# A change to a kernel

A Trainium2 kernel in raw Bass. Each change is traced through the code before it is run; then its result is given, and at the end why.

## The inputs

The reference program's inputs, by name, type and shape:

~~~text
x: float32 [1250, 512]
src: int32 [20000]
dst: int32 [20000]
L0_gnn_W: float32 [512, 512]
L0_gnn_a: float32 [1024, 1]
L0_gnn_base_w: float32 [512, 512]
L0_gnn_spline_w: float32 [512, 512, 8]
L1_gnn_W: float32 [3, 512, 512]
L1_gnn_b: float32 [3, 512]
L1_gnn_gamma: float32 [3, 512]
L1_gnn_beta: float32 [3, 512]
~~~

## The kernel

This version passes the check below. Parts that the changes do not touch are left out, as marked.

~~~python
from contextlib import ExitStack
import concourse.bass as bass
from concourse import mybir
F32 = mybir.dt.float32
F32R = mybir.dt.float32r
F16 = mybir.dt.float16
I32 = mybir.dt.int32
ALU = mybir.AluOpType
ACT = mybir.ActivationFunctionType
AX = mybir.AxisListType.X
P = 128
N = 1250
D = 512
E = 20000
LAYERS = 3
NT = -(-N // P)
NP = NT * P
DC = D // P
NG = 3
G = 418
NGP = NG * G
TAIL = N - (NT - 1) * P
LASTG = N - (NG - 1) * G
SUB = 16
STEPS = NP // SUB
WIN = 4
GRP = 4
GROUPS = STEPS // GRP
VIS = GRP * WIN
MOV = NT * SUB
CP = 80
CHUNKS = 2 * CP
SLOTS = STEPS * WIN
EP = CHUNKS * P
NO_NODE = 4096
FAN = 4
BUFS = 3
SPAN = 256
LOTS = CHUNKS // VIS
SPL = 8
KB = SPL + 1
BLK = DC * D
INV_STEP = 2.5
LEAK = 0.2
EPS = 1e-5
PAIR = 2
UNITS = KB * DC // PAIR
HALVES = DC // PAIR
TWINS = SPL // 2
TURNS = TWINS * HALVES
RING = 6
EARLY = 2
YB = 4
EARLY_SQUARES = (6, 8, 11)
LATE_SQUARES = (1, 3, 5, 7)
LASTS = 3
MASKS = 6
PARTS = (0, P, 2 * P, G - P)
DEN_AT = 480
BOUND = 1.02
FIRST_HALF = 16
SETS = ((0, 4), (4, 7), (7, 10))
LATE = 8
LATE_TURN = (0, 0, 1, 1, 2, 3, 4, 4, 5, 6)
def build(nc, x, xT, src_flat, dst_flat, WT, a_c, wk, gwT, gvec, outT):
    c16_dram = nc.dram_tensor("c16_scratch", (P, NT, NP), F16, kind="Internal").ap()
    x1_dram = nc.dram_tensor("x1_scratch", (D, N), F32, kind="Internal").ap()
    with ExitStack() as ctx:
        def sem(name):
            return ctx.enter_context(nc.semaphore(name))
        base = 16512
        used = {}
        def at(name, col, shape, dt):
            size = 1
            for s in shape:
                size *= s
            size = size * (2 if dt == F16 else 4)
            used[name] = (col, col + -(-size // 4))
            return nc.alloc_sbuf_tensor_at(name, [P, *shape], dt, offset=base + 4 * col)
        Z1, Z2, Z3, Z4, Z5 = 0, 12800, 31232, 36352, 50432
        CT = at("CT", Z1, [NT, NP], F16)
        C16 = at("C16", Z1 + 6400, [NT, NP], F16)
        Wt = at("Wt", Z1, [DC, D], F32)
        AB = at("AB", Z1 + 2048, [2 * DC, P], F32)
        JSQ = at("JSQ", Z1 + 3072, [BLK], F16)
        JST = at("JST", Z1 + 4096, [2, D], F16)
        XT = at("XT", Z1, [DC, NGP], F32)
        CF = at("CF", Z1, [NT, NP], F32R)
# ... lines 89 to 91 left out
        GWH = at("GWH", Z2, [DC, D], F32R)
        XH = at("XH", Z2 + 2048, [DC, NP], F32R)
        XL = at("XL", Z2 + 7168, [DC, NP], F32R)
        C9 = at("C9", Z2 + 12288, [NP], F16)
        GWf = at("GWf", Z4 + 11520, [DC, D], F32)
        GWL = at("GWL", Z2 + 16384, [DC, D], F32R)
        XR = at("XR", Z2, [DC, NGP], F32)
        hx = at("hx", Z3, [NT, D], F32)
        EX = at("EX", Z1 + 11424, [3, G], F32)
        AGG = at("AGG", Z3, [DC, NGP], F32)
        Z = at("Z", Z3, [DC, NGP], F32)
        hH = at("hH", Z4, [NT, D], F16)
        hL = at("hL", Z4 + 2560, [NT, D], F16)
        OR = at("OR", Z4 + 5120, [BUFS, VIS, P], F16)
        OM = at("OM", Z4 + 8192, [BUFS, VIS, MOV], F16)
        drise = at("drise", Z4 + 12032, [2, P], F32)
        jrise = at("jrise", Z4 + 12288, [2, P], F32)
        MSK = at("MSK", Z4 + 5120, [MASKS, NP], F16)
        JHs = [at("JH0", Z4 + 8960, [NT, D], F16), at("JH1", Z4 + 2560, [NT, D], F16)]
        SCR = at("SCR", Z4 + 8960, [2, NP], F16)
        AL12 = at("AL12", Z4 + 5120, [NG - 1, NT, G], F16)
        AL0 = at("AL0", Z4 + 9304, [NT, G], F16)
        JSQ3 = at("JSQ3", Z1 + 6400, [BLK], F16)
        PQ = at("PQ", Z4 + 11520, [2, NP], F32)
        UC = PAIR * G
        kx = at("kx", Z4, [7, UC], F32)
        kr, ka, kb = kx[:, 0:3, :], kx[:, 3:5, :], kx[:, 5:7, :]
        ks2 = [at("ks0", Z1 + 11424, [UC], F32), at("ks1", Z4 + 5856, [UC], F32)]
        kh2 = at("kh", Z4 + 6696, [2, 2, UC], F16)
        kh = [kh2[:, 0, :, :], kh2[:, 1, :, :]]
        km = at("km", Z4 + 8368, [UC], F16)
        BHL = at("BHL", Z1 + 6400, [RING, 2, PAIR, G], F16)
        sq2 = at("sq2", Z4, [2, DC, G], F32)
        lnx = at("lnx", Z4 + 2 * DC * G, [2, G], F32)
        lnp = at("lnp", Z4 + 2 * DC * G + 840, [G], F32)
# ... lines 127 to 129 left out
        YH = at("YH", Z4, [NT, D], F32R)
        YL = at("YL", Z4 + 5120, [NT, D], F32R)
        z5 = [Z5]
        def small(name, shape, dt=F32):
            h = at(name, z5[0], shape, dt)
            z5[0] = -(-used[name][1] // 8) * 8
            return h
# ... lines 137 to 152 left out
        st = small("st", [2, NT])
        mx = small("mx", [6, NT])
        tb = small("tb", [2])
# ... lines 156 to 163 left out
        RDN = small("RDN", [G])
        RDC = small("RDC", [NG, len(PARTS)])
# ... lines 166 to 182 left out
        BF = at("BF", Z4 + 4936, [2, STEPS + 1], F16)
# ... lines 184 to 188 left out
        bank = ctx.enter_context(nc.psum_tensor("bank", [P, 8, 512], F32))
        LNQ = [lnq[:, :], lnq1[:, :]]
# ... lines 191 to 208 left out
        rwin_set = sem("rwin_set")
        rises_set = sem("rises_set")
        rises_done = sem("rises_done")
        ctl_set = sem("ctl_set")
        onehots = sem("onehots")
        g_onehots = sem("g_onehots")
        g_onehots_used = sem("g_onehots_used")
        g_keys = sem("g_keys")
        g_kcur = sem("g_kcur")
        g_copied = sem("g_copied")
        sub_counted = sem("sub_counted")
        sub_copied = sem("sub_copied")
        a_in = sem("a_in")
        ab_set = sem("ab_set")
        t_bound = sem("t_bound")
        tposed = sem("tposed")
        tposed_out = sem("tposed_out")
        squares = sem("squares")
        degs_done = sem("degs_done")
        degs_out = sem("degs_out")
        ln_rowstd = sem("ln_rowstd")
        dvb_set = sem("dvb_set")
        dvc_set = sem("dvc_set")
        ln_inv = sem("ln_inv")
        ln_added = sem("ln_added")
        ln_sqadded = sem("ln_sqadded")
        dv_spread = sem("dv_spread")
        ln_std = sem("ln_std")
        bn_var = sem("bn_var")
        bn_std = sem("bn_std")
        wa_spread = sem("wa_spread")
        ln_rows = sem("ln_rows")
        h_rows = sem("h_rows")
# ... lines 242 to 307 left out
        def each(ap, n):
            return bass.AP(ap.tensor, ap.offset, [ap.ap[0], [0, n], ap.ap[1]])
        def rows_of(row, n):
            return bass.AP(row.tensor, row.offset, [row.ap[0], [0, n], [FAN, row.ap[1][1] // FAN], [1, FAN]])
        def fanned(index, n):
            return bass.AP(index.tensor, index.offset, [index.ap[0], index.ap[1], [0, n // FAN], [1, FAN]])
        def down(col):
            return bass.AP(col.tensor, col.offset, [col.ap[0], [0, P]])
        def fours(onehot):
            return onehot.rearrange("p k (a b) -> p k a b", b=FAN)
        def low_weights(g):
            return AL0 if g == 0 else AL12[:, g - 1, :, :]
        def att_bank(g, k):
            return (3, 4, 3)[g] if k == 0 else 4 * ((g + 1) % 2) + k - 1
        def pq_bank(i):
            return 0 if i == 2 else 6
        def twin(n):
            return n // TURNS, TWINS - 1 - n % TURNS // HALVES, n % HALVES
        def weights(u):
            return WK0[:, u, :, :] if u < 2 else WKh[:, u - 2, :, :]
        def raw_weights(u):
            return WKf[:, u // 2, u % 2 * (BLK // 2):(u % 2 + 1) * (BLK // 2)]
        def ks(i):
            return ks2[i % 2]
        def silu_item(g, h):
            return g * HALVES + h + (2 * TURNS if g == NG - 1 else 0)
        def turn_item(n):
            return 2 * HALVES + n + (HALVES if n >= 2 * TURNS else 0)
        def silu_unit(g, h):
            return g * HALVES + h + (4 * TURNS if g == NG - 1 else 0)
        def turn_unit(n):
            return 2 * HALVES + 2 * n + (HALVES if n >= 2 * TURNS else 0)
        def wide(ap, m):
            return bass.AP(ap.tensor, ap.offset, [ap.ap[0], ap.ap[1], [0, m]])
        block = ctx.enter_context(nc.Block())
        @block.sync
        def _(sp):
# ... lines 345 to 349 left out
            sp.wait_ge(pads_set, 1)
            sp.dma_start(hx[:, 0:NT - 1, :], x[0:(NT - 1) * P, :].rearrange("(t p) d -> p t d", p=P)).then_inc(x_in, 16)
            sp.dma_start(hx[0:TAIL, NT - 1, :], x[(NT - 1) * P:N, :]).then_inc(x_in, 16)
            sp.dma_start(Wt[:, :, :], WT.rearrange("(c p) d -> p c d", p=P)).then_inc(att_in, 16)
            for i in range(KB):
# ... lines 355 to 358 left out
            sp.dma_start(gpar[:, :, :, :], gvec).then_inc(gpar_in, 16)
            sp.wait_ge(sub_copied, GROUPS)
            sp.wait_ge(counts_final, 1)
            sp.dma_start(c16_dram, C16[:, :, :]).then_inc(c16_out, 16)
# ... lines 363 to 385 left out
        def _(pool):
            nc.gpsimd.memset(hx[:, NT - 1, :], 0.0).then_inc(pads_set, 1)
            nc.gpsimd.iota(thr[:, :], pattern=[[SUB, STEPS + 1]], base=0, channel_multiplier=0,
                           allow_small_or_imprecise_dtypes=True)
# ... lines 390 to 395 left out
            nc.gpsimd.iota(koff[:, :], pattern=[[MOV, STEPS]], base=0, channel_multiplier=0,
                           allow_small_or_imprecise_dtypes=True).then_inc(consts_set, 1)
            nc.gpsimd.memset(ident[:, :], 0.0)
            pool.drain()
            nc.gpsimd.affine_select(out=ident[:, :], in_=ident[:, :], compare_op=ALU.not_equal, fill=1.0, base=0,
                                    pattern=[[-1, P]], channel_multiplier=1)
            pool.drain()
            nc.gpsimd.tensor_copy(ident16[:, :], ident[:, :]).then_inc(consts_set, 1)
            pool.wait_ge(a_in, 16)
            nc.gpsimd.tensor_copy(AB[:, :, :], wide(acol[:, :], P)).then_inc(ab_set, 1)
            pool.wait_ge(counts_final, 1)
            pool.wait_ge(sub_copied, GROUPS)
            def feature_rest(t):
                pool.wait_ge(h_high, t + 1)
                nc.gpsimd.tensor_tensor(hL[:, t, :], hx[:, t, :], hH[:, t, :], ALU.subtract).then_inc(h_low, 1)
            pool.wait_ge(t_cols, 1)
            for t in range(NT):
                feature_rest(t)
            pool.wait_ge(agg_unit, (DC + 1) * NG)
            nc.gpsimd.memset(XT[:, :, N:NGP], 0.0).then_inc(xpad_set, 1)
            def split_weights(l):
                pool.wait_ge(gw_high, l + 1)
                nc.gpsimd.tensor_tensor(GWL[:, :, :], GWf[:, :, :], GWH[:, :, :].bitcast(F32), ALU.subtract
                                        ).then_inc(gw_low, 1)
            pool.wait_ge(wk_low, 2 * KB)
            split_weights(0)
            pool.wait_ge(k_used, NG * UNITS + RING)
            nc.gpsimd.memset(XH[:, :, NGP:NP].bitcast(F32), 0.0).then_inc(xpads_zero, 1)
            nc.gpsimd.memset(XL[:, :, NGP:NP].bitcast(F32), 0.0).then_inc(xpads_zero, 1)
            for t in range(NT):
                pool.wait_ge(cf_copied, t + 1)
                d = CF[:, t, t * P:(t + 1) * P]
                nc.gpsimd.tensor_tensor(d, d.bitcast(F32), ident[:, :], ALU.add).then_inc(cf_set, 1)
            for l in range(1, LAYERS):
                pool.wait_ge(y_done, NT * l)
                split_weights(l)
        @block.scalar
        def _(act):
            act.wait_ge(keys_done, 1)
            for k0, k1 in ((0, VIS), (VIS, SLOTS)):
                nc.scalar.copy(kwin[:, k0:k1, :], wide(bank[:, 5, k0:k1], FAN)).then_inc(kwin_set, 1)
            def copy_group(n):
                act.wait_ge(sub_counted, n + 1)
                src = bank[:, 2 * (n % 2):2 * (n % 2) + 2, :].rearrange("p b c -> p (b c)")
                src = src.rearrange("p (w c) -> p w c", w=GRP)[:, :, 0:MOV].rearrange("p w (j d) -> p j w d", d=SUB)
                dst = C16[:, :, n * GRP * SUB:(n + 1) * GRP * SUB].rearrange("p j (w d) -> p j w d", d=SUB)
                nc.scalar.copy(dst, src).then_inc(sub_copied, 1)
            def statistics(t):
                act.wait_ge(x_in, 32)
                for i in range(2):
                    nc.scalar.activation(JST[:, i, :], hx[:, t + i, :], ACT.Identity, accum_out=mv[:, 0, t + i:t + i + 1])
                act.drain()
                nc.scalar.mul(mv[:, 1, t:t + 2], mv[:, 0, t:t + 2], -1.0 / D)
                act.drain()
                for i in range(2):
                    nc.scalar.activation(JST[:, i, :], hx[:, t + i, :], ACT.Square, bias=mv[:, 1, t + i:t + i + 1],
                                         accum_out=mv[:, 2, t + i:t + i + 1])
                act.drain()
            def activations(t):
                act.wait_ge(ln_rows, 1)
                for i in (t, t + 1):
                    nc.scalar.activation(hx[:, i, :], hx[:, i, :], ACT.Relu, bias=lnr[:, 1, i:i + 1],
                                         scale=lnr[:, 0, i:i + 1]).then_inc(h_rows, 1)
            def rounded(t):
                act.wait_ge(h_rows, t + 1)
                nc.scalar.copy(hH[:, t, :], hx[:, t, :]).then_inc(h_high, 1)
            def sum_squares(i, out):
                act.wait_ge(wk_in, 16 * (i + 1))
                if i >= 1:
                    act.wait_ge(squares, i)
                nc.scalar.activation(out[:, :], WKf[:, i, :], ACT.Square, accum_out=wss[:, i:i + 1]).then_inc(squares, 1)
            for n in range(GROUPS):
                copy_group(n)
                if n in (1, 3, 5, 7, 9):
                    statistics(n - 1)
                if n == 10:
                    nc.scalar.activation(lnr[:, 0, :], mv[:, 2, :], ACT.Sqrt, bias=tiny[:, 1:2], scale=1.0 / D
                                         ).then_inc(ln_rowstd, 1)
                if n == 12:
                    act.wait_ge(wa_spread, 1)
                    nc.scalar.activation(JST[:, 0, :], bank[:, 7, :], ACT.Square, accum_out=tb[:, 0:1])
                    act.drain()
                    nc.scalar.activation(tb[:, 1:2], tb[:, 0:1], ACT.Sqrt, bias=tiny[:, 0:1], scale=BOUND * D
                                         ).then_inc(t_bound, 1)
                if 13 <= n < 13 + NT // 2:
                    activations(2 * (n - 13))
                if n >= 13 + NT // 2:
                    for t in range((n - 18) * 5, (n - 17) * 5):
                        rounded(t)
                if n in EARLY_SQUARES:
                    sum_squares(EARLY_SQUARES.index(n), JSQ)
            def transposed(t):
                for b in range(2):
                    act.wait_ge(tposed, 2 * t + b + 1)
                    nc.scalar.copy(CT[:, t, 5 * b * P:5 * (b + 1) * P], bank16[:, 4 + b, 0:5 * P]
                                   ).then_inc(tposed_out, 1)
            transposed(0)
            sum_squares(3, JSQ)
            sum_squares(4, JSQ)
            act.wait_ge(degs_done, 1)
            nc.scalar.activation(dvc[:, :], bank[:, 3, 0:NT], ACT.Sqrt, bias=1.0).then_inc(degs_out, 1)
            act.wait_ge(squares, 5)
            for t in range(1, NT):
                transposed(t)
            def attention_rows(i):
                t0, t1 = SETS[i]
                act.wait_ge(pq_spread, i + 1)
                nc.scalar.copy(PQ[:, 0, t0 * P:t1 * P], bank[:, pq_bank(i), 0:(t1 - t0) * P])
                nc.scalar.copy(PQ[:, 1, t0 * P:t1 * P], bank[:, pq_bank(i) + 1, 0:(t1 - t0) * P]).then_inc(pq_set, 1)
            nc.scalar.activation(mv[:, 0, 0:1], tiny[:, 0:1], ACT.Exp)
            attention_rows(0)
            act.wait_ge(dv_spread, 1)
            nc.scalar.copy(dvb[:, :], bank[:, 3:6, :].rearrange("p b c -> p (b c)")[:, 0:NP]).then_inc(dvb_set, 1)
            attention_rows(1)
            def exponentials(n):
                act.wait_ge(att_sum, n + 1)
                nc.scalar.activation(EX[:, n % 3, :], EX[:, n % 3, :], ACT.Exp, bias=mx[:, 5, n % NT:n % NT + 1]
                                     ).then_inc(exps, 1)
            def weights_high(u):
                act.wait_ge(wscale_set, 1)
                act.wait_ge(agg_unit, DC + 1)
                if u >= 2:
                    act.wait_ge(wk_low, u - 1)
                nc.scalar.mul(weights(u)[:, 0, :], raw_weights(u), wsc[:, 0:1]).then_inc(wk_high, 1)
            exponentials(0)
            for n in range(NG * NT):
                g, j = divmod(n, NT)
                if n + 1 < NG * NT:
                    exponentials(n + 1)
                act.wait_ge(att_f32, n + 1)
                nc.scalar.copy(CT[:, j, g * G:(g + 1) * G], EX[:, n % 3, :]).then_inc(att_high, 1)
                if n == 0:
                    attention_rows(2)
                if n in LATE_SQUARES:
                    sum_squares(5 + LATE_SQUARES.index(n), JSQ3)
                if FIRST_HALF <= n < FIRST_HALF + LATE:
                    weights_high(n - FIRST_HALF)
            nc.scalar.activation(mv[:, 1, 0:1], tiny[:, 0:1], ACT.Silu)
            def agg_half(g, h):
                return AGG[:, PAIR * h:PAIR * h + PAIR, g * G:(g + 1) * G]
            def as_half(ap):
                return ap.rearrange("p (c n) -> p c n", c=PAIR)
            def middle(n):
                g, j, h = twin(n)
                if n >= 3:
                    act.wait_ge(k_cube, n - 2)
                nc.scalar.activation(as_half(kr[:, n % 3, :]), agg_half(g, h), ACT.Abs, bias=cen[:, j:j + 1],
                                     scale=INV_STEP).then_inc(k_far, 1)
            def nearest(n):
                act.wait_ge(k_far, n + 1)
                nc.scalar.activation(kr[:, n % 3, :], kr[:, n % 3, :], ACT.Abs, bias=cen[:, 4:5]).then_inc(k_near, 1)
            def clipped(n):
                act.wait_ge(k_near, n + 1)
                if n >= 2:
                    act.wait_ge(k_cube, n - 1)
                nc.scalar.activation(ka[:, n % 2, :], kr[:, n % 3, :], ACT.Relu, bias=cen[:, 5:6], scale=-1.0)
                nc.scalar.activation(kr[:, n % 3, :], kr[:, n % 3, :], ACT.Relu, bias=cen[:, 6:7], scale=-1.0
                                     ).then_inc(k_clip, 1)
            def scratch_free(i):
                if i >= 2:
                    act.wait_ge(k_low, i - 1)
            def squares_of(n, i):
                act.wait_ge(k_clip, n + 1)
                scratch_free(i)
                nc.scalar.activation(ks(i)[:, :], ka[:, n % 2, :], ACT.Square, scale=(1.0 / 6.0) ** 0.5)
                if n >= 2:
                    act.wait_ge(k_val, n - 1)
                nc.scalar.activation(kb[:, n % 2, :], kr[:, n % 3, :], ACT.Square, scale=(4.0 / 6.0) ** 0.5
                                     ).then_inc(k_sq, 1)
            def silu_of(g, h):
                act.wait_ge(agg_out, (g + 1) * DC)
                scratch_free(silu_item(g, h))
                nc.scalar.activation(as_half(ks(silu_item(g, h))[:, :]), agg_half(g, h), ACT.Silu).then_inc(k_silu, 1)
            def silu_high(g, h):
                act.wait_ge(k_silu, g * HALVES + h + 1)
                act.wait_ge(k_used, silu_unit(g, h) + 1)
                nc.scalar.copy(BHL[:, silu_unit(g, h) % RING, 0, :, :], as_half(ks(silu_item(g, h))[:, :])
                               ).then_inc(k_high, 1)
            def turn_high(n):
                act.wait_ge(k_val, n + 1)
                if n >= 2:
                    act.wait_ge(k_lower, n - 1)
                nc.scalar.copy(kh[n % 2][:, 0, :], ks(turn_item(n))[:, :]).then_inc(k_high, 1)
            act.wait_ge(c16_out, 16)
            act.wait_ge(att_low, NG * NT)
# ... lines 581 to 616 left out
            def deviation(g):
                act.wait_ge(ln_var, g + 1)
                if g >= 2:
                    act.wait_ge(ln_y, g - 1)
                nc.scalar.activation(rst[:, g % 2, :], bank[:, 6 + g % 2, 0:G], ACT.Sqrt, bias=tiny[:, 1:2],
                                     scale=1.0 / D).then_inc(ln_std, 1)
            def high_part(g):
                act.wait_ge(ln_y, g + 1)
                nc.scalar.activation(XH[:, :, g * G:(g + 1) * G], AGG[:, :, g * G:(g + 1) * G], ACT.Relu
                                     ).then_inc(x_high, 1)
            def squared(g):
                act.wait_ge(ln_dev, g + 1)
                if g >= 2:
                    act.wait_ge(ln_sqadded, g - 1)
                nc.scalar.activation(sq2[:, 1 - g % 2, :, :], AGG[:, :, g * G:(g + 1) * G], ACT.Square).then_inc(ln_sqr, 1)
# ... lines 632 to 635 left out
            act.wait_ge(k_used, (NG - 1) * UNITS + RING + 2 * HALVES)
            nc.scalar.copy(GWH[:, :, :], GWf[:, :, :]).then_inc(gw_high, 1)
            deviation(0)
            deviation(1)
# ... lines 640 to 644 left out
            def widen(t):
                act.wait_ge(c16_in, 32)
                act.wait_ge(x1_out, 16)
                act.wait_ge(ln_dev, NG)
                if t >= NT // 2:
                    act.wait_ge(cf_copied, t)
                src = C9[:, :] if t == NT - 1 else C16[:, t, :]
                nc.scalar.copy(CF[:, t, :], src).then_inc(cf_copied, 1)
            def feature_high(l, t):
                act.wait_ge(y_done, l * NT + (t + 1))
                nc.scalar.mul(YH[:, t, :], bank[:, t % YB, :], dvc[:, t:t + 1]).then_inc(y_high, 1)
# ... lines 656 to 660 left out
            def layer(l, first, last):
# ... lines 662 to 665 left out
                if not last:
                    act.wait_ge(gw_in, l * 16 + 32)
                    nc.scalar.copy(GWH[:, :, :], GWf[:, :, :]).then_inc(gw_high, 1)
                for c in range(DC):
                    act.wait_ge(bn_var, l * DC + (c + 1))
                    nc.scalar.activation(bnc[:, 2, c:c + 1], bnm[:, 1:2], ACT.Sqrt, bias=tiny[:, 1:2]).then_inc(bn_std, 1)
                    act.wait_ge(bn_set, l * DC + (c + 1))
                    nc.scalar.activation(Z[:, c, :], Z[:, c, :], ACT.Relu, bias=bnc[:, 1, c:c + 1],
                                         scale=bnc[:, 0, c:c + 1]).then_inc(relu_set, 1)
                    if not last:
                        act.wait_ge(relu_set, l * DC + (c + 1))
                        nc.scalar.copy(XH[:, c, 0:NGP], Z[:, c, :]).then_inc(x_high, 1)
            layer(0, True, False)
            with act.Fori(1, LAYERS - 1) as l:
# ... lines 680 to 682 left out
        def _(dve):
            V = nc.vector
# ... lines 685 to 699 left out
            def flat2(ap):
                return ap.rearrange("p a b -> p (a b)")
# ... lines 702 to 721 left out
            for k0, k1 in ((0, VIS), (VIS, SLOTS)):
                V.tensor_copy(rwin[:, k0:k1, :], wide(bank[:, 6, k0:k1], FAN)).then_inc(rwin_set, 1)
            def stationary(buf, index):
                V.tensor_tensor(fours(OR[:, buf, :, :]), rows_of(iota[:, 0:P], VIS), fanned(index, P), ALU.is_equal)
            def moving(buf, index, ready):
                V.tensor_tensor(fours(OM[:, buf, :, :]), rows_of(iota[:, :], VIS), fanned(index, MOV), ALU.is_equal
                                ).then_inc(ready, 1)
            def row_scales():
                dve.wait_ge(ln_rowstd, 1)
                V.reciprocal(lnr[:, 0, :], lnr[:, 0, :])
                dve.drain()
                V.tensor_tensor(lnr[:, 1, :], mv[:, 1, :], lnr[:, 0, :], ALU.mult).then_inc(ln_rows, 1)
            def order_check():
                V.tensor_tensor(drise[0:CP, :, :], dF[0:CP, :, 1:P + 1], dF[0:CP, :, 0:P], ALU.subtract)
                V.tensor_copy(rises[0:1, :], bank[0:1, 4, 0:STEPS])
                dve.drain()
                V.tensor_scalar(flat2(jrise[0:CP, :, :]), flat2(drise[0:CP, :, :]), 0.0, None, ALU.is_lt, ALU.add,
                                accum_out=flag[0:CP, 0:1])
                V.tensor_tensor(rises[0:1, :], bank[0:1, 4, 1:STEPS + 1], rises[0:1, :], ALU.subtract)
                dve.drain()
                V.tensor_scalar(rises[0:1, :], rises[0:1, :], float(WIN - 1), None, ALU.is_gt, ALU.add,
                                accum_out=flag[0:1, 1:2]).then_inc(rises_set, 1)
            def order_flag():
                dve.wait_ge(rises_done, 1)
                V.tensor_tensor(flag[0:1, 2:3], bank[0:1, 5, 0:1], flag[0:1, 1:2], ALU.add)
                dve.drain()
                V.tensor_copy(ctl[0:1, :], flag[0:1, 2:3]).then_inc(ctl_set, 1)
            for n in range(GROUPS):
                if n >= BUFS:
                    dve.wait_ge(sub_counted, n - BUFS + 1)
                if n < 2:
                    dve.wait_ge(rwin_set, n + 1)
# ... lines 754 to 765 left out
            with dve.If(bad > 0):
                dve.wait_ge(sub_copied, GROUPS)
                dve.wait_ge(g_keys, 1)
                V.tensor_copy(kall[:, :], bank[:, 4, 0:CHUNKS])
                V.tensor_copy(rall[:, :, :], wide(bank[:, 4, CHUNKS:2 * CHUNKS], FAN))
                dve.drain()
                with dve.Fori(0, GROUPS) as n:
                    for w in range(GRP):
                        dve.drain()
                        V.tensor_scalar(kcur[:, :, :], wide(kall[:, :], FAN), koff[:, bass.ds(n * GRP + w, 1)], None,
                                        ALU.subtract).then_inc(g_kcur, 1)
                        dve.wait_ge(g_kcur, n * GRP + (w + 1))
                        for i in range(LOTS):
                            dve.wait_ge(g_onehots_used, n * (GRP * LOTS) + (w * LOTS + i + 1))
                            stationary(i % 2, rall[:, i * VIS:(i + 1) * VIS, :])
                            moving(i % 2, kcur[:, i * VIS:(i + 1) * VIS, :], g_onehots)
                    dve.wait_ge(g_onehots_used, n * (GRP * LOTS) + (GRP * LOTS + 2))
                    for w in range(GRP):
                        ins = V.tensor_copy(C16[:, :, bass.ds(n * (GRP * SUB) + w * SUB, SUB)],
                                            bank[:, w // 2, w % 2 * SPAN:w % 2 * SPAN + MOV].rearrange(
                                                "p (j d) -> p j d", d=SUB))
                    ins.then_inc(g_copied, 1)
                dve.wait_ge(g_copied, 1 + GROUPS)
            V.memset(junk[:, 0:1], 0.0).then_inc(counts_final, 1)
            dve.wait_ge(wa_spread, 1)
            dve.drain()
            def projections(k, t0, t1):
                for t in range(t0, t1):
                    dve.wait_ge(h_rows, t + 1)
                    V.tensor_tensor_reduce(out=JHs[k][:, t, :], in0=hx[:, t, :], in1=bank[:, 6 + k, :], scale=1.0, scalar=0.0,
                                           op0=ALU.mult, op1=ALU.add, accum_out=st[:, k, t:t + 1])
                dve.drain()
            projections(1, 0, NT)
            dve.wait_ge(t_bound, 1)
            V.tensor_scalar(mx[:, 3, :], st[:, 1, :], tb[:, 1:2], None, ALU.add).then_inc(t_cols, 1)
            V.tensor_scalar(mx[:, 5, :], st[:, 1, :], LEAK, None, ALU.mult)
            dve.drain()
            V.tensor_tensor(mx[:, 4, :], st[:, 1, :], mx[:, 5, :], ALU.subtract)
            dve.wait_ge(sub_counted, GROUPS)
            projections(0, 0, NT)
            V.tensor_scalar(mx[:, 1, :], st[:, 0, :], tb[:, 1:2], None, ALU.subtract)
            dve.wait_ge(t_spread, 1)
            trow = bank[:, 0:3, :].rearrange("p b c -> p (b c)")[:, 0:NP]
            def mask(s):
                if s >= MASKS:
                    dve.wait_ge(masked, s - MASKS + 1)
                V.tensor_scalar(MSK[:, s % MASKS, :], C16[:, s, :], 1.0, None, ALU.min).then_inc(mask_set, 1)
            def largest(s):
                if s + 1 < NT:
                    mask(s + 1)
                if s >= 2:
                    dve.wait_ge(masked, s - 1)
                dve.wait_ge(mask_set, s + 1)
                V.tensor_tensor_reduce(out=SCR[:, s % 2, :], in0=MSK[:, s % MASKS, :], in1=trow, scale=1.0, scalar=0.0,
                                       op0=ALU.mult, op1=ALU.max, accum_out=mx[:, 0, s:s + 1]).then_inc(masked, 1)
            def columns(i):
                t = slice(*SETS[i])
                dve.wait_ge(masked, SETS[i][1])
                V.tensor_tensor(mx[:, 0, t], mx[:, 0, t], mx[:, 1, t], ALU.add)
                dve.drain()
                V.scalar_tensor_tensor(mx[:, 1, t], mx[:, 0, t], LEAK, mx[:, 0, t], ALU.mult, ALU.max)
                dve.drain()
                V.tensor_tensor(mx[:, 2, t], st[:, 0, t], mx[:, 1, t], ALU.subtract)
                V.scalar_tensor_tensor(mx[:, 3, t], st[:, 0, t], LEAK, mx[:, 1, t], ALU.mult, ALU.subtract
                                       ).then_inc(pq_cols, 1)
            dve.wait_ge(sub_copied, GROUPS)
            mask(0)
            for i in range(NG):
                for t in range(*SETS[i]):
                    largest(t)
                columns(i)
                if i == 0:
                    dve.wait_ge(degs_out, 1)
                    V.reciprocal(dvc[:, :], dvc[:, :]).then_inc(dvc_set, 1)
            dve.wait_ge(c16_out, 16)
            dve.wait_ge(tposed_out, 2 * NT)
            def attention_sum(n):
                g, j = divmod(n, NT)
                dve.wait_ge(pq_set, g + 1)
                if n >= 3:
                    dve.wait_ge(att_low, n - 2)
                cols = slice(g * G, (g + 1) * G)
                V.scalar_tensor_tensor(EX[:, n % 3, :], PQ[:, 0, cols], mx[:, 4, j:j + 1], PQ[:, 1, cols], ALU.add, ALU.max
                                       ).then_inc(att_sum, 1)
            def attention_low(n):
                g, j = divmod(n, NT)
                dve.wait_ge(att_high, n + 1)
                cols = slice(g * G, (g + 1) * G)
                V.tensor_tensor(low_weights(g)[:, j, :], EX[:, n % 3, :], CT[:, j, cols], ALU.subtract).then_inc(att_low, 1)
            def attention_f32(n):
                g, j = divmod(n, NT)
                dve.wait_ge(exps, n + 1)
                V.scalar_tensor_tensor(EX[:, n % 3, :], EX[:, n % 3, :], 2.0, CT[:, j, g * G:(g + 1) * G], ALU.min, ALU.mult
                                       ).then_inc(att_f32, 1)
            def weight_scale():
# ... lines 861 to 870 left out
                dve.drain()
                V.tensor_scalar(wsc[:, 0:1].bitcast(I32), wsi[:, 1:2], 23, None, ALU.arith_shift_left).then_inc(wscale_set, 1)
                dve.wait_ge(wscale_set, 1)
                V.reciprocal(wsc[:, 1:2], wsc[:, 0:1])
            def denominators(g):
                dve.wait_ge(agg_unit, (DC + 1) * g + 3)
                V.tensor_scalar(RDC[:, g, :], bank[:, att_bank(g, 0), DEN_AT:DEN_AT + len(PARTS)], 1e-30, None, ALU.max
                                ).then_inc(den_out, 1)
                dve.wait_ge(den_out, g + 1)
                V.reciprocal(RDC[:, g, :], RDC[:, g, :]).then_inc(den_cols, 1)
            def denominator_row(g):
                if g >= 1:
                    dve.wait_ge(agg_out, DC * g)
                dve.wait_ge(den_spread, g + 1)
                V.tensor_copy(RDN[:, :], bank[:, att_bank(g, 0), 0:G]).then_inc(rden_set, 1)
            def aggregated(g, c):
                dve.wait_ge(rden_set, g + 1)
                dve.wait_ge(agg_unit, (DC + 1) * g + (1, 2, 4, 5)[c])
                V.tensor_tensor(AGG[:, c, g * G:(g + 1) * G], bank[:, att_bank(g, 1 + c), 0:G], RDN[:, :], ALU.mult
                                ).then_inc(agg_out, 1)
            def weights_low(m):
                dve.wait_ge(wk_high, m + 1)
                V.scalar_tensor_tensor(weights(m)[:, 1, :], raw_weights(m), wsc[:, 0:1], weights(m)[:, 0, :],
                                       ALU.mult, ALU.subtract).then_inc(wk_low, 1)
            def flat(ap):
                return ap.rearrange("p c n -> p (c n)")
            def cube_outer(n, i):
                dve.wait_ge(k_sq, n + 1)
                V.tensor_tensor(ks(i)[:, :], ka[:, n % 2, :], ks(i)[:, :], ALU.mult)
            def cube_inner(n):
                V.tensor_tensor(kb[:, n % 2, :], kr[:, n % 3, :], kb[:, n % 2, :], ALU.mult).then_inc(k_cube, 1)
            def spline(n, i):
                dve.wait_ge(k_cube, n + 1)
                V.tensor_tensor(ks(i)[:, :], ks(i)[:, :], kb[:, n % 2, :], ALU.subtract).then_inc(k_val, 1)
            def above(n):
                g, j, h = twin(n)
                V.tensor_scalar(km[:, :].rearrange("p (c n) -> p c n", c=PAIR),
                                AGG[:, PAIR * h:PAIR * h + PAIR, g * G:(g + 1) * G], (j - 1.5) / INV_STEP, None,
                                ALU.is_ge).then_inc(k_mask, 1)
            def silu_low(g, h):
                i = silu_item(g, h)
                dve.wait_ge(k_high, i + 1)
                slot = BHL[:, silu_unit(g, h) % RING, :, :, :]
                V.tensor_tensor(flat(slot[:, 1, :, :]), ks(i)[:, :], flat(slot[:, 0, :, :]), ALU.subtract).then_inc(k_low, 1)
            def turn_low(n):
                i = turn_item(n)
                dve.wait_ge(k_high, i + 1)
                V.tensor_tensor(kh[n % 2][:, 1, :], ks(i)[:, :], kh[n % 2][:, 0, :], ALU.subtract).then_inc(k_low, 1)
            def both(u):
                return BHL[:, u % RING, :, :, :].rearrange("p i c n -> p i (c n)")
            def upper(n):
                u = turn_unit(n)
                dve.wait_ge(k_low, turn_item(n) + 1)
                dve.wait_ge(k_mask, n + 1)
                dve.wait_ge(k_used, u + 1)
                mask = bass.AP(km[:, :].tensor, km[:, :].offset, [km[:, :].ap[0], [0, 2], km[:, :].ap[1]])
                V.tensor_tensor(both(u), kh[n % 2], mask, ALU.mult).then_inc(k_upper, 1)
            def lower(n):
                u = turn_unit(n)
                dve.wait_ge(k_upper, n + 1)
                dve.wait_ge(k_used, u + 2)
                V.tensor_tensor(both(u + 1), kh[n % 2], both(u), ALU.subtract).then_inc(k_lower, 1)
            def copied(g):
                dve.wait_ge(k_used, g * UNITS + (UNITS + RING))
                dve.wait_ge(xT_in, 16)
                dve.wait_ge(xpad_set, 1)
                for c in range(DC):
                    xc = XT[:, c, g * G:(g + 1) * G]
                    ins = V.scalar_tensor_tensor(xc, bank[:, 4 * (g % 2) + c, 0:G], wsc[:, 1:2], xc, ALU.mult, ALU.add)
                ins.then_inc(kan_copied, 1)
            attention_sum(0)
            for n in range(NG * NT):
# ... lines 943 to 947 left out
                if n == 9:
                    dve.wait_ge(squares, KB)
                    V.tensor_reduce(wsc[:, 0:1], wss[:, :], AX, ALU.add).then_inc(sumsq_set, 1)
                if n == 13:
# ... lines 952 to 1012 left out
            def chunk_sum(out, src, done):
                V.tensor_tensor(out, src[:, 0, :], src[:, 1, :], ALU.add)
                V.tensor_tensor(lnp[:, :], src[:, 2, :], src[:, 3, :], ALU.add)
                dve.drain()
                V.tensor_tensor(out, out, lnp[:, :], ALU.add).then_inc(done, 1)
                dve.drain()
            def added(g):
                if g >= 2:
                    dve.wait_ge(ln_sum, g - 1)
                chunk_sum(lnx[:, g % 2, :], XT[:, :, g * G:(g + 1) * G], ln_added)
            def centered(g):
                dve.wait_ge(ln_sum, g + 1)
                for c in range(DC):
                    ins = V.scalar_tensor_tensor(AGG[:, c, g * G:(g + 1) * G], bank[:, 4 + g % 2, 0:G], -1.0 / D,
                                                 XT[:, c, g * G:(g + 1) * G], ALU.mult, ALU.add)
                ins.then_inc(ln_dev, 1)
            def squares_added(g):
                dve.wait_ge(ln_sqr, g + 1)
                if g >= 2:
                    dve.wait_ge(ln_var, g - 1)
                chunk_sum(LNQ[g % 2], sq2[:, 1 - g % 2, :, :], ln_sqadded)
            def inverse(g):
                dve.wait_ge(ln_std, g + 1)
                V.reciprocal(rst[:, g % 2, :], rst[:, g % 2, :]).then_inc(ln_inv, 1)
            def normalized(g):
                dve.wait_ge(ln_inv, g + 1)
                for c in range(DC):
                    y = AGG[:, c, g * G:(g + 1) * G]
                    ins = V.tensor_tensor(y, y, rst[:, g % 2, :], ALU.mult)
                ins.then_inc(ln_y, 1)
            def split_low(g):
                dve.wait_ge(x_high, g + 1)
                y = slice(g * G, (g + 1) * G)
                V.scalar_tensor_tensor(XL[:, :, y], AGG[:, :, y], 0.0, XH[:, :, y].bitcast(F32), ALU.max, ALU.subtract
                                       ).then_inc(x_low, 1)
            def feature_low(l, t):
                dve.wait_ge(y_high, l * NT + (t + 1))
                V.scalar_tensor_tensor(YL[:, t, :], bank[:, t % YB, :], dvc[:, t:t + 1], YH[:, t, :].bitcast(F32),
                                       ALU.mult, ALU.subtract).then_inc(y_low, 1)
            dve.wait_ge(kan_copied, NG)
            added(0)
# ... lines 1054 to 1075 left out
            def finish(l, c, last):
                if last:
                    dve.wait_ge(xr_in, 16)
                    dve.wait_ge(relu_set, l * DC + (c + 1))
                    V.tensor_tensor(Z[:, c, 0:N], Z[:, c, 0:N], XR[:, c, 0:N], ALU.add).then_inc(out_set, 1)
                else:
                    dve.wait_ge(x_high, l * DC + (NG + c + 1))
                    V.tensor_tensor(XL[:, c, 0:NGP], Z[:, c, :], XH[:, c, 0:NGP].bitcast(F32), ALU.subtract
                                    ).then_inc(x_low, 1)
            def layer(l, first, last):
                for t in range(EARLY if first else 0, NT):
                    feature_low(l, t)
                for c in range(DC):
                    for g in range(NG):
                        u = c * NG + g
                        dve.wait_ge(z_done, l * (DC * NG) + (u + 1))
                        V.tensor_tensor(Z[:, c, g * G:(g + 1) * G], bank[:, YB + u % YB, 0:G],
                                        dvb[:, g * G:(g + 1) * G], ALU.mult).then_inc(z_out, 1)
                        dve.drain()
                        V.bn_stats(bnz[:, g, :], Z[:, c, g * G:min((g + 1) * G, N)])
# ... lines 1096 to 1105 left out
                    V.scalar_tensor_tensor(bnc[:, 1, c:c + 1], bnc[:, 3, c:c + 1], bnc[:, 0, c:c + 1], beta,
                                           ALU.mult, ALU.add).then_inc(bn_set, 1)
                    if c >= 1:
                        finish(l, c - 1, last)
# ... lines 1110 to 1115 left out
        def _(pe):
# ... lines 1117 to 1133 left out
            def spread(b0, cols, t0, t1):
                for i in range(t1 - t0):
                    ins = mm(bank[:, b0 + i // 4, (i % 4) * P:(i % 4 + 1) * P], down(cols[:, t0 + i:t0 + i + 1]), ident[:, :],
                             start=True, stop=True)
                return ins
            def count(b0, w, buf, v0, n, first, last):
                out = bank[:, b0 + w // 2, w % 2 * SPAN:w % 2 * SPAN + MOV]
                for v in range(n):
                    ins = mm(out, OR[:, buf, v0 + v, :], OM[:, buf, v0 + v, :], start=(first and v == 0),
                             stop=(last and v == n - 1))
                return ins
            def weight_rows(i):
                k, c = divmod(i, DC)
                pe.wait_ge(att_in, 16)
                pe.wait_ge(ab_set, 1)
                if k == 0 and c == 0:
                    pe.wait_ge(rwin_set, 2)
                ins = mm(bank[:, 6 + k, :], AB[:, i, :], Wt[:, c, :], start=(c == 0), stop=(c == DC - 1))
                if i == 2 * DC - 1:
                    ins.then_inc(wa_spread, 1)
            for n in range(GROUPS):
# ... lines 1155 to 1157 left out
                for w in range(GRP):
                    ins = count(2 * (n % 2), w, n % BUFS, w * WIN, WIN, True, True)
                ins.then_inc(sub_counted, 1)
                if n == 2:
                    pe.wait_ge(kwin_set, 2)
# ... lines 1163 to 1186 left out
            def degrees():
                for t in range(NT):
                    for s in range(NT):
                        ins = mm(bank[:, 3, t:t + 1], C16[:, s, t * P:(t + 1) * P], ones16[:, 0:1], start=(s == 0),
                                 stop=(s == NT - 1))
                ins.then_inc(degs_done, 1)
# ... lines 1193 to 1217 left out
            def attend(g, k, j):
                cols = slice(g * G, (g + 1) * G)
                hi, lo = CT[:, j, cols], low_weights(g)[:, j, :]
                fh, fl = (h[:, j, (k - 1) * P:k * P] for h in (hH, hL))
                parts = [(fh, hi), (fh, lo), (fl, hi)]
                for i, (lhs, m) in enumerate(parts):
                    ins = mm(bank[:, att_bank(g, k), 0:G], lhs, m,
                             start=(j == 0 and i == 0), stop=(j == NT - 1 and i == len(parts) - 1))
                if j == NT - 1:
                    ins.then_inc(agg_unit, 1)
            def weight_sums(g):
                for i, c0 in enumerate(PARTS):
                    out = bank[:, att_bank(g, 0), DEN_AT + i:DEN_AT + i + 1]
                    for j in range(NT):
                        for low in range(2):
                            m = low_weights(g)[:, j, c0:c0 + P] if low else CT[:, j, g * G + c0:g * G + c0 + P]
                            ins = mm(out, m, ones16[:, 0:1], start=(j == 0 and low == 0), stop=(j == NT - 1 and low == 1))
                ins.then_inc(agg_unit, 1)
            def sums_spread(g):
                pe.wait_ge(den_cols, g + 1)
                for i, c0 in enumerate(PARTS):
                    ins = mm(bank[:, att_bank(g, 0), c0:c0 + P], down(RDC[:, g, i:i + 1]), ident[:, :], start=True, stop=True)
                ins.then_inc(den_spread, 1)
# ... lines 1241 to 1274 left out
            def means(g):
                pe.wait_ge(ln_added, g + 1)
                if g >= 2:
                    pe.wait_ge(ln_dev, g - 1)
                mm(bank[:, 4 + g % 2, 0:G], ones[:, :], lnx[:, g % 2, :], start=True, stop=True).then_inc(ln_sum, 1)
            def variances(g):
                pe.wait_ge(ln_sqadded, g + 1)
                if g >= 2:
                    pe.wait_ge(ln_std, g - 1)
                mm(bank[:, 6 + g % 2, 0:G], ones[:, :], LNQ[g % 2], start=True, stop=True).then_inc(ln_var, 1)
            def unit(g, u, v):
                for o in range(DC):
                    for q in range(PAIR):
                        wcol = q * D + o * P
                        wh, wl = (weights(u)[:, i, wcol:wcol + P] for i in range(2))
                        bh, bl = (BHL[:, v % RING, i, q, :] for i in range(2))
                        for i, (lhs, rhs) in enumerate(((wh, bh), (wh, bl), (wl, bh))):
                            ins = mm(bank[:, 4 * (g % 2) + o, 0:G], lhs, rhs, start=(u == 0 and q == 0 and i == 0),
                                     stop=(u == UNITS - 1 and q == PAIR - 1 and i == 2))
                ins.then_inc(k_used, 1)
            def silu_units(g):
                for h in range(HALVES):
                    pe.wait_ge(k_low, silu_item(g, h) + 1)
                    unit(g, h, silu_unit(g, h))
# ... lines 1299 to 1327 left out
            def feature(t, c):
                xh, xl = (X[:, c, t * P:(t + 1) * P] for X in (XH, XL))
                for i, (lhs, rhs) in enumerate(((xh, GWH), (xh, GWL), (xl, GWH))):
                    ins = mm(bank[:, t % YB, :], lhs, rhs[:, c, :], start=(c == 0 and i == 0),
                             stop=(c == DC - 1 and i == 2))
                if c == DC - 1:
                    ins.then_inc(y_done, 1)
# ... lines 1335 to 1366 left out
_ORDER = ["x", "xT", "src_flat", "dst_flat", "WT", "a_c", "wk", "gwT", "gvec"]
def kernel(**inputs):
# ... lines 1369 to 1393 left out
    aps = [nc.dram_tensor(f"in_{k}", arrays[k].shape, mybir.dt.from_np(arrays[k].dtype), kind="ExternalInput").ap()
           for k in _ORDER]
    out = nc.dram_tensor("outT", (D, N), F32, kind="ExternalOutput").ap()
# ... lines 1397 to 1400 left out
~~~

## The check

Each version is built for the chip and then run in the instruction-level simulator with its race detector on. The run must end, and the outputs must be finite and agree with the reference within bounds. A version can fail by a data race, a semaphore race, a deadlock, NaN or inf, wrong values, a read of memory that it has not written, or a refusal by the build. The simulator fills memory that was never written with NaN and refuses most reads of bytes that still belong to an earlier tile.

## Change 1, to the kernel above

~~~diff
--- before.py
+++ after.py
@@ -52,9 +52,10 @@
 EARLY = 2
 YB = 4
 EARLY_SQUARES = (6, 8, 11)
-LATE_SQUARES = (1, 3, 5, 7)
+LATE_SQUARES = (0, 1, 3, 4, 6, 7)
 LASTS = 3
 MASKS = 6
+LOT = 5
 PARTS = (0, P, 2 * P, G - P)
 DEN_AT = 480
 BOUND = 1.02
@@ -107,7 +108,9 @@
         drise = at("drise", Z4 + 12032, [2, P], F32)
         jrise = at("jrise", Z4 + 12288, [2, P], F32)
         MSK = at("MSK", Z4 + 5120, [MASKS, NP], F16)
-        JHs = [at("JH0", Z4 + 8960, [NT, D], F16), at("JH1", Z4 + 2560, [NT, D], F16)]
+        JH = at("JH", Z4 + 2560, [NT, D], F16)
+        SH = at("SH", Z4 + 8960, [LOT, D], F32)
+        WA = at("WA", Z4 + 12552, [D], F32)
         SCR = at("SCR", Z4 + 8960, [2, NP], F16)
         AL12 = at("AL12", Z4 + 5120, [NG - 1, NT, G], F16)
         AL0 = at("AL0", Z4 + 9304, [NT, G], F16)
@@ -221,6 +224,9 @@
         a_in = sem("a_in")
         ab_set = sem("ab_set")
         t_bound = sem("t_bound")
+        wa_set = sem("wa_set")
+        s_products = sem("s_products")
+        s_sums = sem("s_sums")
         tposed = sem("tposed")
         tposed_out = sem("tposed_out")
         squares = sem("squares")
@@ -408,6 +414,15 @@
             def feature_rest(t):
                 pool.wait_ge(h_high, t + 1)
                 nc.gpsimd.tensor_tensor(hL[:, t, :], hx[:, t, :], hH[:, t, :], ALU.subtract).then_inc(h_low, 1)
+            def product(t):
+                pool.wait_ge(h_rows, t + 1)
+                if t >= LOT:
+                    pool.wait_ge(s_sums, t - LOT + 1)
+                nc.gpsimd.tensor_tensor(SH[:, t % LOT, :], hx[:, t, :], WA[:, :], ALU.mult).then_inc(s_products, 1)
+            pool.wait_ge(sub_counted, GROUPS)
+            pool.wait_ge(wa_set, 1)
+            for t in range(NT):
+                product(t)
             pool.wait_ge(t_cols, 1)
             for t in range(NT):
                 feature_rest(t)
@@ -473,6 +488,7 @@
                                          ).then_inc(ln_rowstd, 1)
                 if n == 12:
                     act.wait_ge(wa_spread, 1)
+                    nc.scalar.copy(WA[:, :], bank[:, 6, :]).then_inc(wa_set, 1)
                     nc.scalar.activation(JST[:, 0, :], bank[:, 7, :], ACT.Square, accum_out=tb[:, 0:1])
                     act.drain()
                     nc.scalar.activation(tb[:, 1:2], tb[:, 0:1], ACT.Sqrt, bias=tiny[:, 0:1], scale=BOUND * D
@@ -489,14 +505,21 @@
                     act.wait_ge(tposed, 2 * t + b + 1)
                     nc.scalar.copy(CT[:, t, 5 * b * P:5 * (b + 1) * P], bank16[:, 4 + b, 0:5 * P]
                                    ).then_inc(tposed_out, 1)
+            def projected(t):
+                act.wait_ge(s_products, t + 1)
+                nc.scalar.activation(SH[:, t % LOT, :], SH[:, t % LOT, :], ACT.Identity, accum_out=st[:, 0, t:t + 1]
+                                     ).then_inc(s_sums, 1)
+            for t in range(4):
+                projected(t)
             transposed(0)
-            sum_squares(3, JSQ)
-            sum_squares(4, JSQ)
+            projected(4)
+            projected(5)
             act.wait_ge(degs_done, 1)
             nc.scalar.activation(dvc[:, :], bank[:, 3, 0:NT], ACT.Sqrt, bias=1.0).then_inc(degs_out, 1)
-            act.wait_ge(squares, 5)
             for t in range(1, NT):
                 transposed(t)
+                if t <= 4:
+                    projected(t + 5)
             def attention_rows(i):
                 t0, t1 = SETS[i]
                 act.wait_ge(pq_spread, i + 1)
@@ -527,7 +550,7 @@
                 if n == 0:
                     attention_rows(2)
                 if n in LATE_SQUARES:
-                    sum_squares(5 + LATE_SQUARES.index(n), JSQ3)
+                    sum_squares(3 + LATE_SQUARES.index(n), JSQ3)
                 if FIRST_HALF <= n < FIRST_HALF + LATE:
                     weights_high(n - FIRST_HALF)
             nc.scalar.activation(mv[:, 1, 0:1], tiny[:, 0:1], ACT.Silu)
@@ -792,7 +815,7 @@
             def projections(k, t0, t1):
                 for t in range(t0, t1):
                     dve.wait_ge(h_rows, t + 1)
-                    V.tensor_tensor_reduce(out=JHs[k][:, t, :], in0=hx[:, t, :], in1=bank[:, 6 + k, :], scale=1.0, scalar=0.0,
+                    V.tensor_tensor_reduce(out=JH[:, t, :], in0=hx[:, t, :], in1=bank[:, 6 + k, :], scale=1.0, scalar=0.0,
                                            op0=ALU.mult, op1=ALU.add, accum_out=st[:, k, t:t + 1])
                 dve.drain()
             projections(1, 0, NT)
@@ -802,8 +825,6 @@
             dve.drain()
             V.tensor_tensor(mx[:, 4, :], st[:, 1, :], mx[:, 5, :], ALU.subtract)
             dve.wait_ge(sub_counted, GROUPS)
-            projections(0, 0, NT)
-            V.tensor_scalar(mx[:, 1, :], st[:, 0, :], tb[:, 1:2], None, ALU.subtract)
             dve.wait_ge(t_spread, 1)
             trow = bank[:, 0:3, :].rearrange("p b c -> p (b c)")[:, 0:NP]
             def mask(s):
@@ -833,6 +854,10 @@
             for i in range(NG):
                 for t in range(*SETS[i]):
                     largest(t)
+                if i == 0:
+                    dve.wait_ge(s_sums, NT)
+                    V.tensor_scalar(mx[:, 1, :], st[:, 0, :], tb[:, 1:2], None, ALU.subtract)
+                    dve.drain()
                 columns(i)
                 if i == 0:
                     dve.wait_ge(degs_out, 1)
~~~

### Trace

1. The diff, in order.
- `LATE_SQUARES` grows from 4 to 6 entries; `LOT = 5` is new.
- `JHs` becomes one `JH` at Z4+2560. New `SH` at Z4+8960, [5, 512] F32; new `WA` at Z4+12552, [512] F32.
- New semaphores `wa_set`, `s_products`, `s_sums`.
- Pool: `product(t)` for ten tiles, placed before `t_cols`.
- Scalar: at n == 12 bank 6 is copied to `WA`; `projected(t)` sums SH into `st[:, 0, t]`; squares 3 and 4 leave the early part; the late index base becomes 3.
- Vector: `projections(0, 0, NT)` and its `mx[:, 1, :]` line go; the latter returns inside the `i == 0` branch after `s_sums` reaches NT.

2. Constants. NT = 10, NP = 1280, STEPS = 80, GROUPS = 20, MOV = 160, KB = 9. Squares: three early ones give indices 0, 1, 2, and late ones give 3 to 8 at n = 0, 1, 3, 4, 6, 7. That makes nine, and `dve.wait_ge(squares, KB)` at n == 9 is met. Each call with i >= 1 waits for `squares` at i, so the increments are chained, and dropping `act.wait_ge(squares, 5)` loses no count.

3. Does the n = 0 square write `JSQ3` over live counts? JSQ3 is 1024 columns from Z1+6400, at the head of C16. The scalar queue first passes `act.wait_ge(att_f32, 1)`. Vector issued that item behind `dve.wait_ge(c16_out, 16)` and `dve.wait_ge(tposed_out, 2 * NT)`, and its own masks are done through `masked`. The degrees are closed by `degs_done`. C16 is saved and transposed by then, so this place closes.

4. WA occupies Z4+12552 to Z4+13064. OM is 3*16*160 halves, 3840 columns, from Z4+8192 to Z4+12032. drise ends at 12288 and jrise at 12544. So the write at n == 12 misses all three. PQ (Z4+11520 to 14080) and GWf (11520 to 13568) cover it later. The first PQ write follows `pq_spread`, whose columns come from `columns(0)`, and that follows `dve.wait_ge(s_sums, NT)`, hence the last product. The GWf load lies in left-out lines. The writer of WA precedes its readers by `pool.wait_ge(wa_set, 1)`.

5. Bank 6 is read by Scalar after `wa_spread`. Vector's `projections(1, ...)` reads bank 7. The later `pq_bank` writes to bank 6 are behind the columns. The PSUM source is read by Scalar and never by Pool: `product` takes hx and WA, both SBUF, so the operands are legal.

6. SH against the one-hots. SH is 5*512 columns, Z4+8960 to 11520, inside OM. Pool waits `sub_counted` at 20, so PE has finished reading the regular OM. The fallback branch writes OM buffers 0 and 1 again, up to Z4+10752. Pool has already passed `pool.wait_ge(counts_final, 1)`, which Vector raises after that branch. This closes in both branches.

7. SH ring. product(0) to product(4) fill slots 0 to 4. product(5) writes slot 0 after `s_sums` >= 1, that is, after `projected(0)`; product(9) writes slot 4 after `s_sums` >= 5. Scalar reads slot t % 5 after `s_products` >= t + 1. Scalar's order is projected 0 to 3, transposed(0), 4, 5, the degrees root, then transposed(1) and 6, transposed(2) and 7, transposed(3) and 8, transposed(4) and 9. Every t from 0 to 9 occurs once. Pool and Scalar agree between themselves.

8. Who else touches Z4+8960? `SCR = at("SCR", Z4 + 8960, [2, NP], F16)` still begins there. It is 2*1280 halves, 1280 columns, so Z4+8960 to 10240. SH slot 0 is 8960 to 9472, slot 1 is 9472 to 9984, slot 2 is 9984 to 10496. SCR half 0 (8960 to 9600) covers slot 0 and part of slot 1; half 1 (9600 to 10240) covers the rest of slot 1 and half of slot 2. Formerly JH0 shared those bytes, but JH0 and SCR were both written by Vector with a drain between. Now SH belongs to Pool and Scalar.

9. Does any wait put `largest(0)` after the last use of slots 0 to 2? Those slots serve t = 0, 1, 2 and again 5, 6, 7, so `s_sums` >= 8 is needed. Vector's printed path is: `projections(1)`, `t_bound`, `t_cols`, `sub_counted`, `t_spread`, `sub_copied`, `mask(0)`, then `largest(0)` with `mask_set`. None of these counts products or sums. The only wait on `s_sums` is in the `i == 0` branch after the loop over `range(*SETS[0])`, so `largest(0)` to `largest(3)` have already written both SCR halves.

10. Could `t_spread` supply the order indirectly? It is raised by PE in left-out lines, and no hunk alters PE. It would have to follow an action of Scalar placed after `projected(7)`, such as the copies of transposed(3). The printed lines show no such edge: `t_spread` delivers `trow` in banks 0 to 2, while transposes use banks 4 and 5. Waiting for `t_cols` gives nothing, since Vector raises that from `st[:, 1, :]` and `tb[:, 1:2]`, not from `st[:, 0, :]`. PE could only inherit the edge through `tposed_out`.

11. A concrete overlap: Vector writes SCR half 0 in `largest(0)` while Pool writes or Scalar reads slot 0 for t = 5. Scalar reaches projected(5) only after transposed(0), and the t = 7 sum after transposed(2). The Trainium skill's overview says engines run in parallel and synchronize only through semaphores. The drain and queue order on Vector cannot protect another engine's bytes. Half-precision scratch inside fp32 products could also spoil `st[:, 0, :]`, but the unordered access is met first.

12. Remaining places. MSK ends at 5120 + 3840 = 8960, just clear of SH. `mx[:, 1, :]` is set for all ten columns before `columns(0)`, with a drain. A cycle would arise if PE awaited `pq_cols` before the transposes Scalar needs ahead of projected(9). That PE order is left out and is not assumed.

13. Ranking: the SCR against SH overlap comes first, as it is reached at the first `largest` call, before the `s_sums` wait. The possible PE cycle is later and unproved. The forecast is a data race in SBUF between Vector's scratch output and the Pool/Scalar product tiles, with the small doubt that hidden PE ordering covers it.

Verdict before the run: it fails with a data race (chance of passing: 8 in 100).

### Result

The version read memory that it had not written, or went out of bounds.

~~~text
RuntimeError: Attempt to read data for sbuf tensor SH_79 (id: 36) accessed memory that's potentially conflicting with
  - SCR_81 (line 80, 
~~~

## Trying a fix

Steps 8 and 9 found this. The message sets reads of `SH_79`, id 36, against `SCR_81`; its text is cut after line 80. A repair can separate their bytes, or hold `largest(0)` back. Separation adds no wait against the hidden PE order.

~~~diff
--- before.py
+++ after.py
@@ -56,5 +56,5 @@
 LASTS = 3
 MASKS = 6
-LOT = 5
+LOT = 3
 PARTS = (0, P, 2 * P, G - P)
 DEN_AT = 480
@@ -110,5 +110,5 @@
         MSK = at("MSK", Z4 + 5120, [MASKS, NP], F16)
         JH = at("JH", Z4 + 2560, [NT, D], F16)
-        SH = at("SH", Z4 + 8960, [LOT, D], F32)
+        SH = at("SH", Z4 + 10240, [LOT, D], F32)
         WA = at("WA", Z4 + 12552, [D], F32)
         SCR = at("SCR", Z4 + 8960, [2, NP], F16)
~~~

SCR ends at Z4+10240; three SH slots take 1536 columns to 11776, below `drise` and `WA`. OM there is closed by `sub_counted` and `counts_final`. PQ reuses 11520 onward only after `s_sums` reaches NT. The ring follows `LOT`: product(t) waits for projected(t - 3), an acyclic order. The remaining risk is a hidden PE order that needs `pq_cols` before late transposes, or a second overlap in left-out lines; a pass is likelier. Chance of passing: 80 in 100.

The patched version passed the check.

The pass confirms that separate bytes for `SH` and `SCR` remove the refused read, and that the shorter ring ends its run; the patched version was not run on a chip. The patch cures the fault and adds no wait to `largest`. It gives up two product slots, so Pool can be at most three products ahead of Scalar's sums. That PQ follows Pool's last use of `SH` and `WA` is in printed lines: Scalar writes PQ first in `attention_rows(0)`, which its queue reaches after `projected(9)`, and that one waits for the last product. The route through `pq_spread`, which step 4 used, would rest on left-out PE lines, and so does the order of the load into `GWf`.

## Why change 1 failed

The deciding rule is the checker's: most reads through one tensor of bytes that another tensor has since written are refused, this read among them. A chip could be harmed too: engines order themselves only through semaphores, as the Trainium skill's overview says, and no printed wait holds `largest` back, so half-precision scratch could enter `st[:, 0, :]`. How often is not known.

Before the change Vector alone wrote `JH0` and `SCR`, with `dve.drain()` between, and no printed line read JH0.

The trace in hindsight. Steps 8 and 9 found the right pair and the missing wait, and their column counts hold. Steps 11 and 13 went wrong in naming the failure: "the unordered access is met first". Step 11 pictured only accesses at the same moment, Vector writing "while Pool writes or Scalar reads slot 0". Its last sentence did touch scratch inside the products, but only as wrong values met later, and not as a read that the checker refuses. Two separate `at(...)` names over the same bytes, plus the stated refusal to read another tile's bytes, pointed to a refused read as soon as the sequence product, scratch write, sum occurs.

Step 10 held: PE is unchanged, so it cannot wait on `s_sums`, and after `projected(7)` the next thing Scalar signals is `tposed_out`. Whether `t_spread` waited on it stood in omitted lines. The result shows that no ordering protected this read in the run.

Step 12 raised a possible PE cycle. The patched version keeps the same placement of `projected` and `transposed`, with a shorter ring, and ended its run, so that cycle is absent there.

To carry over. When scratch that nobody read becomes data handed from one engine to another, recheck every tensor placed over its columns for a wait on the last reader. If another name can write the bytes between the handoff's write and read, expect this checker to refuse the read as well as a race to exist.
